# A change to a kernel

A Trainium2 kernel in raw Bass. Each change is traced through the code before it is run; then its result is given, and at the end why.

## The inputs

From the reference program:

~~~python
kernel_name = 'mk_prb_d2_jaxref_r8_0c3c84'
~~~

The reference program's inputs, by name, type and shape:

~~~text
L0_attn_x: float32 [8, 512, 128]
L0_attn_Q: float32 [64, 128, 16]
L0_attn_K: float32 [64, 128, 16]
L0_attn_V: float32 [64, 128, 16]
L0_attn_W: float32 [128, 64, 16]
L0_ffn_router_weight: float32 [32, 128]
L0_ffn_e_score_bias: float32 [32]
L0_ffn_gate_up_proj: float32 [32, 128, 128]
L0_ffn_down_proj: float32 [32, 128, 64]
L0_ffn_shared_gate_w: float32 [128, 128]
L0_ffn_shared_up_w: float32 [128, 128]
L0_ffn_shared_down_w: float32 [128, 128]
L1_attn_norm_w: float32 [128]
L1_attn_Wq: float32 [128, 128]
L1_attn_Wk: float32 [128, 64]
L1_attn_Wv: float32 [128, 64]
L1_attn_Wo: float32 [128, 128]
L1_attn_gate: float32 []
L1_attn_log_temperature: float32 []
L1_ffn_qweights: int32 [6, 128, 128]
L1_ffn_scales: float32 [6, 128, 8]
L1_ffn_biases: float32 [6, 128]
L1_ffn_lora_a: float32 [6, 32, 128]
L1_ffn_lora_b: float32 [6, 128, 32]
L1_ffn_ln_gamma: float32 [3, 128]
L1_ffn_ln_beta: float32 [3, 128]
~~~

## The kernel

This version passes the check below. Parts that the changes do not touch are left out, as marked.

~~~python
from contextlib import ExitStack
import concourse.bass as bass
from concourse import mybir
F32 = mybir.dt.float32
F32R = mybir.dt.float32r
BF16 = mybir.dt.bfloat16
I32 = mybir.dt.int32
U32 = mybir.dt.uint32
ACT = mybir.ActivationFunctionType
ALU = mybir.AluOpType
AX = mybir.AxisListType.X
P = 128
B, T, D = 8, 512, 128
TILES = T // P
H0, DQ = 16, 64
PAIRS = H0 // 2
E, I, TOPK = 32, 64, 6
UNITS = 1 + E // 2
H1, KV1, HD1 = 4, 2, 32
# ... lines 20 to 31 left out
G = 4
ROUNDS0 = B * PAIRS
# ... lines 34 to 37 left out
NCH = len(CHUNKS)
SCORE_BANK = [0, 2, 4]
SCORE_COL = {3: 0, 2: 0, 0: 384, 1: 0}
TURNS = 5
VHALVES = H0 * DQ // 512
FILLS = TILES * VHALVES
RROWS = 3
# ... lines 45 to 61 left out
def build(nc, a, out_dram):
    with ExitStack() as ctx:
# ... lines 64 to 67 left out
        x_all = sb("x_all", [P, B, TILES, D])
# ... lines 69 to 74 left out
        pt1 = sb("pt1", [P, 2, TILES, TILES, P])
# ... lines 76 to 88 left out
        wo1 = sb("wo1", [P, D])
# ... lines 90 to 97 left out
        ident = sb("ident", [P, P])
# ... lines 99 to 118 left out
        rrow = sb("rrow", [P, RROWS, T])
        pt = sb("pt", [P, 2, TILES, TILES, P])
# ... lines 121 to 133 left out
        spread = crow[:, 0, :].rearrange("p (t d) -> p t d", d=D)
# ... lines 135 to 139 left out
        ss1 = sb("ss1", [P, G, TILES * (H1 + KV1)])
        rn1 = sb("rn1", [P, G, TILES * (H1 + KV1)])
        with ExitStack() as first:
            gu_hi = first.enter_context(nc.sbuf_tensor("gu_hi", [P, UNITS, 2 * P], F32R))
            with ExitStack() as raw:
                gu_raw = raw.enter_context(nc.sbuf_tensor("gu_raw", [P, UNITS, 2 * P], F32))
            gu_lo = first.enter_context(nc.sbuf_tensor("gu_lo", [P, UNITS, 2 * P], F32R))
# ... lines 147 to 150 left out
        flat_pt = pt[:, :, :, :, :].rearrange("p h j t q -> p (h j t q)")
        flat_yt = yt[:, :, :].rearrange("p n t -> p (n t)")
        flat_crow = crow[:, :, :].rearrange("p n t -> p (n t)")
        flat_rrow = rrow[:, :, :].rearrange("p n t -> p (n t)")
# ... lines 155 to 163 left out
        xn1 = [rows(room[g][:, 0:T]) for g in range(G)]
        ht = [room[g][:, T:2 * T] for g in range(G)]
        gt = [room[g][:, 2 * T:3 * T] for g in range(G)]
        zn = [rows(room[g][:, 3 * T:4 * T]) for g in range(G)]
        qkv1 = [rows(room[g][:, 4 * T:6 * T]) for g in range(G)]
        kn1 = [rows(room[g][:, 6 * T:7 * T]) for g in range(G)]
        y1t = [room[g][:, 7 * T:8 * T] for g in range(G)]
        QK = (H1 + KV1) * HD1
        sq1 = [rows(room[g][:, 6 * T:6 * T + TILES * QK]) for g in range(G)]
        psum = ctx.enter_context(nc.psum_tensor("psum", [P, 8, 512], F32))
        bank = [psum[:, i, :] for i in range(8)]
        TURN_BANK0 = [7, 2, 3, 5, 4]
        TURN_BANK0_FIRST = [6, 2, 3, 5, 4]
# ... lines 177 to 182 stand in the diff
        SUMS = bank[5]
        ACC = bank[7]
        def rows_bank(b):
            return bank[7]
        WEIGHTS_BANK = bank[6]
        UNIT_BANKS = [bank[0:2], bank[2:4]]
        def qk_banks(n):
            if n < ROUNDS0 and n % PAIRS < 3:
                return [(bank[4], bank[5]), (bank[6], bank[5]), (bank[7], bank[6])][n % PAIRS]
            if n >= ROUNDS0 and (n - ROUNDS0) % G == 1:
                return bank[4], bank[5]
            return bank[6], bank[7]
        def logits_bank(b):
# ... lines 196 to 203 stand in the diff
        wqkv_loaded = [sem(f"wqkv_loaded{i}") for i in range(3)]
        router_loaded = sem("router_loaded")
        gu_loaded = sem("gu_loaded")
        lora_loaded = sem("lora_loaded")
        w1_loaded = sem("w1_loaded")
        w1_taken = sem("w1_taken")
        w_loaded = sem("w_loaded")
        ident_ready = sem("ident_ready")
# ... lines 212 to 253 left out
        exp1_done = [[sem(f"exp1_done{c}{h}") for h in range(2)] for c in range(NCH)]
        turned1 = [sem(f"turned1_{s}") for s in range(TURNS)]
        pt1_ready = [sem(f"pt1_ready{s}") for s in range(TURNS)]
        spread_ready = sem("spread_ready")
        sums_turned = sem("sums_turned")
        rrow_ready = sem("rrow_ready")
# ... lines 260 to 263 left out
        y_divided = sem("y_divided")
        y_done = sem("y_done")
        y_ready = sem("y_ready")
# ... lines 267 to 280 left out
        rows_done = sem("rows_done")
        rows_ready = sem("rows_ready")
# ... lines 283 to 319 left out
        GROUPS = B // G
# ... lines 321 to 347 left out
        def _(sp):
            def load_x(b):
                sp.dma_start(x_all[:, b, :, :], x_v[b, :, :, :]).then_inc(x_loaded[b], 16)
# ... lines 351 to 376 left out
            def spread_sums0(b, p):
                n = b * PAIRS + p
                if n >= RROWS:
                    sp.wait_ge(y_divided, n - RROWS + 1)
                for h in range(2):
                    sp.dma_start(rrow[h * DQ:(h + 1) * DQ, n % RROWS, :], sums[b, p, h, :].partition_broadcast(DQ)).then_inc(rrow0_loaded[n % RROWS], 16)
            for b in range(B):
# ... lines 384 to 389 left out
                for u in range(2, UNITS):
# ... lines 391 to 394 left out
                    if b == 0:
                        sp.wait_ge(y_done, PAIRS)
                        if u == 2:
                            for dst, src in lora_loads:
                                sp.dma_start(dst, src).then_inc(lora_loaded, 16)
                if b == 0:
                    sp.wait_ge(hm_ready, UNITS - 1)
                    sp.wait_ge(y_divided, PAIRS)
                    for dst, src in w1_loads:
                        sp.dma_start(dst, src).then_inc(w1_loaded, 16)
                    sp.wait_ge(lin_ready, 1)
            for b in range(B - 1):
# ... lines 407 to 413 stand in the diff
        @block.gpsimd
        def _(pool):
            setup = Chain(pool, pool_setup, 0)
            pool.memset(mhalf[:, :], -0.5).then_inc(pool_setup, 1)
            setup.n += 1
            setup.step(pool.memset(ident[:, :], 0.0))
            pool.affine_select(out=ident[:, :], in_=ident[:, :], compare_op=ALU.not_equal, fill=1.0, base=0,
                               pattern=[[-1, P]], channel_multiplier=1).then_inc(ident_ready, 1)
            def inv_sqrt0(b):
                s = slice(b * TILES, (b + 1) * TILES)
                pool.wait_ge(var_ready, b + 2)
                pool.tensor_tensor(rstd[:, s], var[:, s], mhalf[:, s], ALU.pow).then_inc(rstd_ready, 1)
            def causal_pieces(later, hide, k):
                for h in range(P // k):
                    rows_h = slice(h * k, (h + 1) * k)
# ... lines 429 to 434 left out
            for half in range(2):
                s = slice(half * TILES // 2, (half + 1) * TILES // 2)
                pool.wait_ge(var_ready, half + 1)
# ... lines 438 to 440 left out
            def spread_sums1(n):
                pool.wait_ge(rinv_ready, ROUNDS0 + 2 * n + 2)
                if n:
                    pool.wait_ge(sums_turned, n)
                heads = rinv1[:, :].rearrange("p (h t) -> p t h", h=H1)
                pool.tensor_copy(spread[:, :, :].rearrange("p t (h m) -> p t h m", h=H1),
                                 heads.unsqueeze(3).to_broadcast([P, TILES, H1, HD1])).then_inc(spread_ready, 1)
            def divide_pair(b, p):
                n = b * PAIRS + p
                pool.wait_ge(rrow0_loaded[n % RROWS], 32 * (n // RROWS + 1))
                pool.wait_ge(y_ready, n + 1)
                pool.tensor_tensor(yt[:, p, :], yt[:, p, :], rrow[:, n % RROWS, :], ALU.mult).then_inc(y_divided, 1)
# ... lines 453 to 480 left out
            def second_layer_weights():
# ... lines 482 to 487 left out
                pool.tensor_tensor(lin[:, :, :], lin[:, :, :], wf, ALU.add).then_inc(lin_ready, 1)
# ... lines 489 to 510 left out
            for q in range(GROUPS):
                n0 = q * G
                def inv_sqrt(k, g):
# ... lines 514 to 516 left out
                    pool.tensor_tensor(nmr[:, s], nmean[:, s], rstd[:, s], ALU.mult).then_inc(nmr_ready, 1)
                def add_rows1(g):
                    pool.wait_ge(tr1_done[g], q + 1)
                    pool.tensor_tensor(xn1[g], xn1[g], x_all[:, n0 + g, :, :], ALU.add).then_inc(xr_ready[g], 1)
                def inv_norms(g, half):
                    c = slice(half * TILES // 2 * (H1 + KV1), (half + 1) * TILES // 2 * (H1 + KV1))
                    pool.wait_ge(ss1_ready, n0 + g + 1)
                    pool.tensor_tensor(rn1[:, g, c], ss1[:, g, c], mhalf[:, 0:TILES // 2 * (H1 + KV1)], ALU.pow).then_inc(rn1_ready, 1)
# ... lines 525 to 572 left out
                for g in range(G):
# ... lines 574 to 576 left out
                    if g < G - 1:
                        pool.wait_ge(rrow_ready, n0 + g + 1)
                        pool.wait_ge(y_ready, copied1(n0 + g + 1))
                        pool.tensor_tensor(y1t[g], y1t[g], rrow[:, 0, :], ALU.mult).then_inc(y_divided, 1)
        @block.scalar
        def _(act):
# ... lines 583 to 586 left out
            def high_wqkv(i):
                ab, pairs = WQKV_PIECES[i]
                act.wait_ge(wqkv_loaded[i], 16)
                act.activation(wqkv_hi[:, ab, pairs, :], wqkv_raw[:, ab, pairs, :], ACT.Copy).then_inc(wqkv_hi_ready, 1)
            high_wqkv(0)
            for half in range(2):
                c = slice(half * T // 2, (half + 1) * T // 2)
                act.wait_ge(tr_done, half + 1)
                act.activation(xt_hi[:, 0, c], bank[4 + half][:, 0:T // 2], ACT.Copy).then_inc(xt_hi_ready, 1)
            act.wait_ge(router_loaded, 32)
            act.activation(rw_hi, rw_raw, ACT.Copy).then_inc(rw_hi_ready, 1)
            high_wqkv(1)
            def split_gu(k):
                u = GU_PIECES[k]
                act.wait_ge(gu_loaded, 16)
                act.activation(gu_hi[:, u, :], gu_raw[:, u, :], ACT.Copy).then_inc(gu_hi_ready, 1)
            def second_layer_weights():
                act.wait_ge(w_loaded, W_LOADS)
                act.activation(wqkv1[:, :], wqkv1[:, :], ACT.Copy, scale=norm_w[:, 0:1])
                act.activation(wo1[:, :], wo1[:, :], ACT.Copy, scale=gate1[:, 0:1]).then_inc(act_setup, 1)
                act.wait_ge(lora_done, 1)
                act.activation(lora[:, 0:512], bank[4], ACT.Copy).then_inc(lora_taken, 1)
                act.activation(lora[:, 512:NLIN * D], bank[5][:, 0:NLIN * D - 512], ACT.Copy).then_inc(lora_taken, 1)
# ... lines 610 to 612 left out
            def copy_xt(b):
                act.wait_ge(tr_done, b + 2)
                act.activation(xt_hi[:, b % 2, :], bank[4], ACT.Copy).then_inc(xt_hi_ready, 1)
# ... lines 616 to 631 left out
            def take_values(b, fills):
                for f in fills:
                    t, half = f // VHALVES, f % VHALVES
                    act.wait_ge(v_done, b * FILLS + f + 1)
                    act.activation(v_all[:, t, half * 512:(half + 1) * 512], bank[4 + f % 2], ACT.Copy).then_inc(v_taken, 1)
            def round_q(n, scale):
                act.wait_ge(qk_done, n * 2 + 1)
                act.activation(qk_hi[:, n % 2, 0, :], qk_banks(n)[0], ACT.Copy, scale=scale).then_inc(qk_hi_ready, 1)
            def round_k(n):
                act.wait_ge(qk_done, n * 2 + 2)
                act.activation(qk_hi[:, n % 2, 1, :], qk_banks(n)[1], ACT.Copy).then_inc(qk_hi_ready, 1)
            def take_tile1(rnd):
                act.wait_ge(turned, turn_count(rnd, 4))
                act.activation(pt[:, :, 0:2, 1, :], turn_bank(rnd, 4).rearrange("p (h j q) -> p h j q", h=2, q=P), ACT.Copy).then_inc(pt4_ready, 1)
            def exps1(k, c, h):
# ... lines 647 to 649 left out
                if c == 0 and k >= 2:
                    act.wait_ge(rinv_ready, ROUNDS0 + k - 1)
# ... lines 652 to 655 left out
                last.then_inc(exp1_done[c][h], 1)
            def take_tile1_1(k):
                act.wait_ge(turned1[4], k + 1)
                act.activation(turned_rows1(k)[:, :, 0:2, 1, :], turn_bank1(k, 4).rearrange("p (h j q) -> p h j q", h=2, q=P), ACT.Copy).then_inc(pt1_ready[4], 1)
            def take_sums1(n):
                act.wait_ge(sums_turned, n + 1)
                act.wait_ge(y_divided, ROUNDS0 + n)
                act.activation(rrow[:, 0, :], SUMS, ACT.Copy).then_inc(rrow_ready, 1)
            def take_sums0(b):
                act.wait_ge(rinv0_turned, b + 1)
                act.activation(rinv0_rows, SUMS[0:PAIRS * 2 * TILES, 0:P], ACT.Copy).then_inc(rinv0_copied, 1)
            def copy_y(n):
                act.wait_ge(y_done, n + 1)
                act.activation(yt[:, n % PAIRS, :], bank[6], ACT.Copy).then_inc(y_ready, 1)
            def high_part(n, u):
# ... lines 671 to 676 left out
                act.activation(hm_hi[u % 3], sg[u % 3], ACT.Copy).then_inc(hi_ready, 1)
            def copy_acc(b):
                act.wait_ge(acc_done, b + 1)
                act.activation(acc_cols, ACC, ACT.Copy).then_inc(acc_copied, 1)
# ... lines 681 to 685 left out
            def copy_combt(b):
                act.wait_ge(combt_done, b + 1)
                act.activation(combt, WEIGHTS_BANK[:, 0:P], ACT.Copy).then_inc(combt_ready, 1)
            def first_layer(b):
# ... lines 690 to 693 left out
                for p in range(PAIRS):
# ... lines 695 to 716 left out
                    if b == 0 and p >= PAIRS - len(DOWN_PIECES):
                        u = DOWN_PIECES[p - PAIRS + len(DOWN_PIECES)]
                        act.wait_ge(w_loaded, W_LOADS)
                        act.activation(down_hi[:, u, :], down_raw[:, u, :], ACT.Copy).then_inc(down_hi_ready, 1)
                    if b == 0 and p < len(GU_PIECES):
                        split_gu(p)
                    if b == 0 and p == len(GU_PIECES):
                        act.wait_ge(w_loaded, W_LOADS)
                        act.activation(w_out0[:, :, :], w_out0[:, :, :], ACT.Copy, scale=OUT0).then_inc(act_setup, 1)
                for u in range(UNITS):
# ... lines 727 to 729 left out
                    if b == B - 1:
                        if u in ROWS1_AFTER:
                            act.wait_ge(y_done, ROUNDS0)
# ... lines 733 to 749 left out
            def take_ht(q, g, first=0):
                act.wait_ge(tr1_done[g], q + 1)
                act.activation(ht[g], bank[first + g], ACT.Copy).then_inc(ht_ready[g], 1)
            def norm_rows1(n0, g):
                act.wait_ge(x1_rstd_ready, n0 + g + 1)
                for t in range(TILES):
                    k = (n0 + g) * TILES + t
                    last = act.activation(xn1[g][:, t, :], x_all[:, n0 + g, t, :], ACT.Identity, scale=rstd[:, k:k + 1], bias=nmr[:, k:k + 1])
                last.then_inc(row1_ready[g], 1)
# ... lines 759 to 765 left out
            for q in range(GROUPS):
# ... lines 767 to 826 left out
                def copy_y1(g):
                    act.wait_ge(y_done, ROUNDS0 + n0 + g + 1)
                    act.activation(y1t[g], bank[6], ACT.Copy).then_inc(y_ready, 1)
                exps1(2 * n0, 0, 0)
                exps1(2 * n0, 0, 1)
                round_q(ROUNDS0 + n0 + 1, 1.0)
                round_k(ROUNDS0 + n0 + 1)
                for g in range(G):
                    ka = 2 * (n0 + g)
                    kb = ka + 1
                    if g:
                        take_tile1_1(ka - 1)
                        if g + 1 < G:
                            round_k(ROUNDS0 + n0 + g + 1)
# ... lines 841 to 844 left out
                    exps1(kb, 0, 1)
                    exps1(kb, 0, 0)
# ... lines 847 to 850 left out
                    exps1(kb, 1, 0)
                    exps1(kb, 1, 1)
                    exps1(kb, 2, 0)
                    exps1(kb, 2, 1)
                    if g + 1 < G:
                        exps1(kb + 1, 0, 0)
                        exps1(kb + 1, 0, 1)
                    if g + 2 < G:
                        round_q(ROUNDS0 + n0 + g + 2, 1.0)
                take_tile1_1(2 * (n0 + G) - 1)
# ... lines 861 to 866 stand in the diff
        @block.vector
        def _(dve):
            chain = Chain(dve, dve_chain, 0)
            def stats0(b):
                dve.wait_ge(x_loaded[b], 16)
                for t in range(TILES):
                    last = dve.bn_stats(stats[:, b * TILES + t, :], x_all[:, b, t, :])
                chain.step(last)
            def variances0(b):
                s = slice(b * TILES, (b + 1) * TILES)
# ... lines 877 to 879 left out
                dve.tensor_scalar(var[:, s], mv[:, s, 1], EPS, None, ALU.add).then_inc(var_ready, 1)
            def norm_tile(b, t, dst):
                return dve.tensor_scalar(dst[:, t, :], x_all[:, b, t, :], mv_b[:, b, t, 0:1], rstd_b[:, b, t:t + 1], ALU.subtract, ALU.mult)
# ... lines 883 to 903 left out
            def take_logits(b):
# ... lines 905 to 909 left out
                dve.tensor_tensor(rl[:, :, :], rl[:, :, :], lg[:, :, 0, :], ALU.add).then_inc(logits_taken, 1)
                dve.wait_ge(logits_taken, b + 1)
                chain.step(dve.tensor_reduce(sm, rl[:, :, :], AX, ALU.max, negate=True))
                dve.tensor_tensor(rl[:, :, :], rl[:, :, :], over_experts(sm), ALU.add).then_inc(rl_ready, 1)
# ... lines 914 to 936 left out
            def route_divide():
                chain.step(dve.reciprocal(ri, sm))
                dve.tensor_tensor(comb_et, comb[:, :, :], over_experts(ri), ALU.mult).then_inc(comb_ready, 1)
# ... lines 940 to 954 left out
            def rest_q(n, scale):
                dve.wait_ge(qk_hi_ready, n * 2 + 1)
                dve.scalar_tensor_tensor(qk_lo[:, n % 2, 0, :], qk_banks(n)[0], scale, qk_hi[:, n % 2, 0, :].bitcast(F32),
                                         ALU.mult, ALU.subtract).then_inc(qk_lo_ready, 1)
# ... lines 959 to 961 left out
            def take_turned(rnd, steps):
                for s in steps:
                    dve.wait_ge(turned, turn_count(rnd, s))
                    dve.tensor_copy(pt[:, s % 2, :, 3 - s // 2, :], turn_bank(rnd, s).rearrange("p (j q) -> p j q", q=P)).then_inc(pt_ready, 1)
# ... lines 966 to 976 left out
            def take_turned1(k, steps):
                for s in steps:
                    dve.wait_ge(turned1[s], k + 1)
                    dve.tensor_copy(turned_rows1(k)[:, s % 2, :, 3 - s // 2, :], turn_bank1(k, s).rearrange("p (j q) -> p j q", q=P)).then_inc(pt1_ready[s], 1)
# ... lines 981 to 986 left out
            def invert_sums1(k):
                if k % 2 == 0 and k:
                    dve.wait_ge(spread_ready, k // 2)
                for c in range(NCH):
                    for h in range(2):
                        dve.wait_ge(exp1_done[c][h], k + 1)
                dve.reciprocal(rinv1[:, k % 2 * 2 * TILES:(k % 2 + 1) * 2 * TILES], rsum[:, k % 2, :]).then_inc(rinv_ready, 1)
            def first_variances(half):
# ... lines 995 to 998 left out
                dve.tensor_scalar(var[:, s], mv[:, s, 1], EPS, None, ALU.add).then_inc(var_ready, 1)
# ... lines 1000 to 1004 left out
            for half in range(2):
                c = slice(half * T // 2, (half + 1) * T // 2)
                dve.wait_ge(xt_hi_ready, half + 1)
                dve.tensor_tensor(xt_lo[:, 0, c], bank[4 + half][:, 0:T // 2], xt_hi[:, 0, c].bitcast(F32), ALU.subtract).then_inc(xt_lo_ready, 1)
# ... lines 1009 to 1015 left out
            def gate(n, u):
                dve.wait_ge(silu_done, n + 1)
                dve.tensor_tensor(sg[u % 3], sg[u % 3], UNIT_BANKS[u % 2][1], ALU.mult).then_inc(su_done, 1)
# ... lines 1019 to 1021 left out
            def hidden(b, u):
# ... lines 1023 to 1025 left out
                dve.tensor_tensor(sg[u % 3], sg[u % 3], crow[:, m % CROWS, :], ALU.mult).then_inc(hm_ready, 1)
            def add_rows(b):
                dve.wait_ge(acc_turned, b + 1)
                x = x_all[:, b, :, :].rearrange("p t d -> p (t d)")
                dve.tensor_tensor(x, x, rows_bank(b), ALU.add).then_inc(x1_ready, 1)
# ... lines 1031 to 1074 left out
            def row_stats(b, src, out_sem):
# ... lines 1076 to 1083 left out
                dve.tensor_scalar(var[:, s], mv[:, s, 1], EPS, None, ALU.add).then_inc(out_sem, 1)
            def norm_rows1(n0, g):
                dve.wait_ge(x1_rstd_ready, n0 + g + 1)
                for t in range(TILES):
                    k = (n0 + g) * TILES + t
                    last = dve.tensor_scalar(xn1[g][:, t, :], x_all[:, n0 + g, t, :], mv[:, k, 0:1], rstd[:, k:k + 1], ALU.subtract, ALU.mult)
                last.then_inc(row1_ready[g], 1)
# ... lines 1091 to 1098 left out
            for q in range(GROUPS):
# ... lines 1100 to 1105 left out
                def add_hidden(k, g):
                    dve.wait_ge(f_done, (q * (BLOCKS - 1) + k) * G + g + 1)
                    dve.scalar_tensor_tensor(ht[g], bank[g], bias_col[:, 2 * k + 1:2 * k + 2], ht[g], ALU.add, ALU.add).then_inc(h_ready, 1)
                def take_ffn(g):
# ... lines 1110 to 1112 left out
                    dve.tensor_tensor(x, x, bank[g], ALU.add).then_inc(ffn_ready, 1)
# ... lines 1114 to 1134 left out
                rest_k(ROUNDS0 + n0)
# ... lines 1136 to 1145 left out
                rest_q(ROUNDS0 + n0 + 1, 1.0)
                rest_k(ROUNDS0 + n0 + 1)
                def add_attention(g, n0=n0):
                    dve.wait_ge(rows_done, n0 + g + 1)
                    dve.tensor_tensor(x_all[:, n0 + g, :, :].rearrange("p t d -> p (t d)"), rows1_bank(g), xn1[g].rearrange("p t d -> p (t d)"),
                                      ALU.add).then_inc(rows_ready, 1)
                for g in range(G):
                    ka = 2 * (n0 + g)
                    kb = ka + 1
                    if g:
                        take_turned1(ka - 1, [2])
                        if g + 1 < G:
                            rest_q(ROUNDS0 + n0 + g + 1, 1.0)
                        row_maxima1(ka, 1)
                    row_maxima1(ka, 2)
                    if g == 0:
                        take_turned1(ka, [1, 0])
                    elif g + 1 < G:
                        rest_k(ROUNDS0 + n0 + g + 1)
                    row_maxima1(kb, 0)
                    if g:
                        take_turned1(ka, [1, 0])
                    take_turned1(ka, [2, 3] if g else [3, 2])
                    invert_sums1(ka)
# ... lines 1170 to 1175 stand in the diff
                        dve.wait_ge(rows_ready, n0 + 1)
                        norm_rows1(n0 + G, 0)
                    if g:
                        add_attention(g - 1)
                    elif q == 0:
                        add_rows(B - 1)
                    take_turned1(kb, [1])
                    invert_sums1(kb)
                    take_turned1(kb, [3])
                    if q == 0 and 0 < g < G - 1:
# ... lines 1186 to 1206 stand in the diff
                    stats1(q + 1, 0, 0)
                dve.wait_ge(y_done, ROUNDS0 + n0 + G)
                dve.wait_ge(rrow_ready, n0 + G)
                dve.tensor_tensor(y1t[G - 1], bank[6], rrow[:, 0, :], ALU.mult).then_inc(y_divided, 1)
                if q + 1 < GROUPS:
                    stats1(q + 1, 0, 1)
                add_attention(G - 1)
                if q + 1 < GROUPS:
                    dve.wait_ge(rows_ready, n0 + G)
                    norm_rows1(n0 + G, G - 1)
                    stats1(q + 1, 0, 2)
        @block.tensor
        def _(pe):
            mm = nc.tensor.matmul
            K = dict(skip_group_check=True)
            def transpose_rows(dst, src):
                for t in range(TILES):
                    last = nc.tensor.transpose(dst[:, t * P:(t + 1) * P], src[:, t, :], ident[:, :])
                return last
            pe.wait_ge(ident_ready, 1)
            def keep_at_work(times):
                for _ in range(times):
                    mm(bank[0][:, 0:P], ident[:, :], ident[:, :], start=True, stop=True)
            keep_at_work(WARM)
            def add_lora():
                pe.wait_ge(lora_loaded, 16 * len(lora_loads))
                o = psum[:, 4:6, :].rearrange("p b n -> p (b n)")
                for i in range(NLIN):
                    last = mm(o[:, i * D:(i + 1) * D], la[:, i, :], lb[:, i, :], start=True, stop=True)
# ... lines 1236 to 1241 left out
            def project_values(b, fills):
                for f in fills:
                    t, half = f // VHALVES, f % VHALVES
# ... lines 1245 to 1254 left out
            def score_products(rnd, c, masked=False):
                hi, lo = qk_hi[:, rnd % 2, :, :], qk_lo[:, rnd % 2, :, :]
# ... lines 1257 to 1274 left out
            def product1(k, c, t, part):
                hi, lo = qk_hi[:, k // 2 % 2, :, :], qk_lo[:, k // 2 % 2, :, :]
# ... lines 1277 to 1297 left out
            def turn1(k, s):
                blocks(turn_bank1(k, s), s).then_inc(turned1[s], 1)
# ... lines 1300 to 1309 left out
            def turn_sums1(n):
                pe.wait_ge(spread_ready, n + 1)
                transpose_rows(SUMS, spread).then_inc(sums_turned, 1)
            def turn_sums0(b):
                pe.wait_ge(rinv_ready, (b + 1) * PAIRS)
                pe.wait_ge(pt_ready, (b + 1) * PAIRS * (TURNS - 1))
                nc.tensor.transpose(SUMS[0:PAIRS * 2 * TILES, 0:P], rinv0[:, :], ident[:, :]).then_inc(rinv0_turned, 1)
            def weigh_values(Y, heads, m):
                for k in range(TILES):
                    first = max(k, 1)
# ... lines 1320 to 1326 left out
                last.then_inc(y_done, 1)
            def weigh_pair(n):
                p = n % PAIRS
                pe.wait_ge(pt4_ready, n + 1)
                pe.wait_ge(pt_ready, (n + 1) * (TURNS - 1))
# ... lines 1332 to 1341 left out
            def unit_down(b, u):
# ... lines 1343 to 1349 left out
                split_matmul(nc, ACC, (down_hi[:, u, :], down_lo[:, u, :]), (hm_hi[u % 3], hm_lo[u % 3]), u == 0, False, **K).then_inc(down_done, 1)
            def project_out(b, i):
                pe.wait_ge(y_divided, b * PAIRS + 2 * i + 2)
# ... lines 1353 to 1360 left out
            def turn_rows(q, g, first=0):
                pe.wait_ge(row1_ready[g], q + 1)
                transpose_rows(bank[first + g], xn1[g]).then_inc(tr1_done[g], 1)
# ... lines 1364 to 1385 left out
            def turn_weights(b):
                pe.wait_ge(comb_ready, b + 1)
                nc.tensor.transpose(WEIGHTS_BANK[:, 0:P], rexp[:, :, :].rearrange("p t e -> p (t e)"), ident[:, :]).then_inc(combt_done, 1)
# ... lines 1389 to 1391 left out
            def score_group(n):
                p = n % PAIRS
                if p:
                    pe.wait_ge(pt_ready, (n - 1) * (TURNS - 1) + 3)
# ... lines 1396 to 1408 left out
                if p:
                    pe.wait_ge(pt_ready, n * (TURNS - 1))
# ... lines 1411 to 1415 left out
            def slot(n):
# ... lines 1417 to 1434 left out
                if p < PAIRS - 2:
                    if p:
                        pe.wait_ge(y_ready, n)
# ... lines 1438 to 1440 left out
                    pe.wait_ge(pt_ready, n * (TURNS - 1) + 1)
                    project_qk(n + 2, [1])
                else:
                    pe.wait_ge(y_ready, n)
                    turn_weights(b)
                    if b:
                        pe.wait_ge(pt_ready, n * (TURNS - 1) + 1)
# ... lines 1448 to 1469 left out
            def units(b):
# ... lines 1471 to 1477 left out
                pe.wait_ge(pt_ready, n * (TURNS - 1) + 3)
                project_unit(b, 1)
                pe.wait_ge(y_ready, n)
                weigh_pair(n)
                turn_sums0(b)
                for u in range(2, UNITS):
                    project_unit(b, u)
                    if b < B - 1:
# ... lines 1486 to 1489 left out
                        if u == QK_AFTER:
                            pe.wait_ge(y_ready, n + 1)
# ... lines 1492 to 1498 left out
                    elif u in TURN1_AFTER:
# ... lines 1500 to 1502 left out
                        if g == 2:
                            pe.wait_ge(y_ready, ROUNDS0)
# ... lines 1505 to 1525 left out
            def lin_in(q, k, g):
                if k:
                    pe.wait_ge(h_ready, (q * (BLOCKS - 1) + k - 1) * G + g + 1)
                else:
                    pe.wait_ge(ht_ready[g], q + 1)
                mm(bank[g], bias_on[0:96, :], bias_bf[0:96, 2 * k, :].unsqueeze(1).to_broadcast([96, TILES, D]), start=True, stop=False, **K)
                for t in range(TILES):
                    last = mm(bank[g][:, t * P:(t + 1) * P], ht[g][:, t * P:(t + 1) * P], lin[:, 2 * k, :], start=False, stop=True, **K)
                last.then_inc(lin_done, 1)
# ... lines 1535 to 1539 left out
            lin_in(0, 0, 0)
            unit_down(B - 1, UNITS - 2)
            lin_in(0, 0, 1)
            project_out(B - 1, 1)
            lin_in(0, 0, 2)
            unit_down(B - 1, UNITS - 1)
            project_out(B - 1, 2)
            for q in range(GROUPS):
                n0 = q * G
                def turn_q(g):
                    pe.wait_ge(qkn_ready, n0 + g + 1)
                    transpose_rows(qk_banks(ROUNDS0 + n0 + g)[0], qkv1[g][:, :, 0:H1 * HD1]).then_inc(qk_done, 1)
                def turn_k(g):
                    transpose_rows(qk_banks(ROUNDS0 + n0 + g)[1], kn1[g]).then_inc(qk_done, 1)
                def weigh_batch(g):
                    v1 = (H1 + KV1) * HD1
                    for s in range(TURNS):
# ... lines 1557 to 1579 stand in the diff
                        pe.wait_ge(qkv1_ready, n0 + g)
                    elif q == 0:
                        pe.wait_ge(acc_copied, B)
                    else:
                        pe.wait_ge(y_divided, ROUNDS0 + n0)
                        pe.wait_ge(rows_ready, n0 - 1)
                    o = psum[:, 6:8, :].rearrange("p b n -> p (b n)")
                    for t in range(TILES):
                        last = mm(o[:, t * QKV1:(t + 1) * QKV1], ht[g][:, t * P:(t + 1) * P], wqkv1[:, :], start=True, stop=True)
                    last.then_inc(qkv1_done, 1)
                def turn_norm(k, g):
# ... lines 1591 to 1594 left out
                    elif q and g:
                        pe.wait_ge(rrow_ready, n0)
                    for t in range(TILES):
                        pe.wait_ge(zn_ready, ((q * BLOCKS + k) * G + g) * TILES + t + 1)
                        last = nc.tensor.transpose(bank[4 + g % 2][:, t * P:(t + 1) * P], zn[g][:, t, :], ident[:, :])
                    last.then_inc(znt_done, 1)
                def lin_out(k, g):
                    pe.wait_ge(gt_ready, (q * BLOCKS + k) * G + g + 1)
                    if k < BLOCKS - 1:
                        mm(bank[g], lin[:, 2 * k + 1, :], gt[g], start=True, stop=True).then_inc(f_done, 1)
                        return
                    mm(bank[g], bias_on[0:96, :], bias_bf[0:96, NLIN - 1, :].unsqueeze(1).to_broadcast([96, TILES, D]), start=True, stop=False, **K)
                    for t in range(TILES):
                        c = slice(t * P, (t + 1) * P)
                        mm(bank[g][:, c], ht[g][:, c], ident[:, :], is_transpose=True, start=False, stop=False, **K)
                        last = mm(bank[g][:, c], gt[g][:, c], lin[:, NLIN - 1, :], start=False, stop=True, **K)
                    last.then_inc(ffn_done, 1)
                turn_norm(0, 0)
                if q == 0:
# ... lines 1614 to 1619 left out
                    lin_in(q, 0, 3)
                else:
# ... lines 1622 to 1624 left out
                    turn_rows(q, 3)
                project_qkv(1)
                if q:
                    lin_in(q, 0, 3)
                    turn_norm(0, 2)
                lin_out(0, 1)
                lin_in(q, 1, 0)
# ... lines 1632 to 1634 left out
                lin_in(q, 1, 1)
# ... lines 1636 to 1638 left out
                lin_in(q, 1, 2)
                lin_out(1, 0)
                lin_in(q, 1, 3)
# ... lines 1642 to 1644 left out
                lin_in(q, 2, 0)
                lin_out(1, 1)
                turn_norm(1, 2)
                turn_k(0)
                lin_in(q, 2, 1)
                turn_norm(1, 3)
                lin_out(1, 2)
                lin_out(1, 3)
                def output_rows(g, n0=n0):
                    pe.wait_ge(rrow_ready, n0 + g + 1)
                    pe.wait_ge(y_divided, ROUNDS0 + n0 + g + 1)
                    for t in range(TILES):
# ... lines 1657 to 1669 stand in the diff
                turn_norm(2, 1)
                pe.wait_ge(qk_lo_ready, (ROUNDS0 + n0) * 2 + 2)
                tile_products1(2 * n0, 0, 3)
                masks1(2 * n0, 0).then_inc(scored1[0], 1)
                lin_out(2, 0)
                lin_out(2, 1)
                turn_norm(2, 2)
                turn_norm(2, 3)
# ... lines 1678 to 1686 left out
                for h in range(2):
                    pe.wait_ge(exp1_done[0][h], 2 * n0 + 1)
                tile_products1(2 * n0, 2, 1)
                masks1(2 * n0, 2).then_inc(scored1[2], 1)
                def first_pair(k):
                    for g in range(2, G):
                        pe.wait_ge(ffn_ready, n0 + g + 1)
                    turn1(k, 1)
                    turn1(k, 0)
                    pe.wait_ge(qk_lo_ready, (ROUNDS0 + n0 + 1) * 2 + 2)
                    tile_products1(k + 1, 0, 3)
                    masks1(k + 1, 0).then_inc(scored1[0], 1)
                    pe.wait_ge(exp1_done[1][1], k + 1)
                    turn1(k, 3)
                    pe.wait_ge(exp1_done[1][0], k + 1)
                    turn1(k, 2)
                    for h in range(2):
                        pe.wait_ge(exp1_done[2][h], k + 1)
                    turn1(k, 4)
                def even_pair(k, g):
                    pe.wait_ge(pt1_ready[1], k)
                    pe.wait_ge(pt1_ready[3], k)
                    masks1(k, 1, True)
                    for h in range(2):
                        pe.wait_ge(exp1_done[0][h], k + 1)
                    products_beside(k).then_inc(scored1[1], 1)
                    pe.wait_ge(pt1_ready[2], k)
                    pe.wait_ge(pt1_ready[4], k)
# ... lines 1715 to 1717 left out
                    if g + 1 < G:
                        pe.wait_ge(qk_lo_ready, (ROUNDS0 + n0 + g + 1) * 2 + 1)
                    weigh_batch(g - 1)
                    pe.wait_ge(exp1_done[1][1], k + 1)
                    turn1(k, 1)
                    if g + 1 < G:
                        pe.wait_ge(qk_lo_ready, (ROUNDS0 + n0 + g + 1) * 2 + 2)
                    else:
                        pe.wait_ge(rows_ready, n0 + g - 1)
                    turn1(k, 3)
                    pe.wait_ge(exp1_done[1][0], k + 1)
                    turn1(k, 0)
                    for h in range(2):
                        pe.wait_ge(exp1_done[2][h], k + 1)
                    turn1(k, 2)
                    turn_sums1(n0 + g - 1)
                def odd_pair(k, g):
                    pe.wait_ge(pt1_ready[0], k)
                    pe.wait_ge(pt1_ready[1], k)
                    masks1(k, 1, True)
                    if g + 1 < G:
                        pe.wait_ge(qk_lo_ready, (ROUNDS0 + n0 + g + 1) * 2 + 2)
                        if g:
                            for h in range(2):
                                pe.wait_ge(exp1_done[0][h], k + 1)
                        else:
                            pe.wait_ge(pt1_ready[2], k)
                            pe.wait_ge(pt1_ready[3], k)
# ... lines 1746 to 1749 left out
                    if g:
                        pe.wait_ge(pt1_ready[2], k)
                        pe.wait_ge(rrow_ready, n0 + g)
                    else:
                        for h in range(2):
                            pe.wait_ge(exp1_done[0][h], k + 1)
                    tile_products1(k, 2, 1)
                    masks1(k, 2).then_inc(scored1[2], 1)
                    if g + 1 < G:
                        masks1(k + 1, 0).then_inc(scored1[0], 1)
                    if g:
                        pe.wait_ge(pt1_ready[3], k)
                        turn1(k - 1, 4)
                        pe.wait_ge(y_ready, copied1(n0 + g - 1))
# ... lines 1764 to 1769 stand in the diff
                    elif q == 0:
                        pe.wait_ge(pt1_ready[4], k)
                        turn_acc(B - 1)
                    pe.wait_ge(exp1_done[1][0], k + 1)
                    turn1(k, 1)
                    if g + 2 < G:
                        pe.wait_ge(pt1_ready[0], k + 1)
                        turn_q(g + 2)
                    pe.wait_ge(exp1_done[1][1], k + 1)
                    turn1(k, 3)
                    if g + 2 < G:
                        if g:
                            pe.wait_ge(rows_ready, n0 + g)
                        elif q == 0:
                            pe.wait_ge(x1_ready, B)
                        else:
                            pe.wait_ge(pt1_ready[4], k)
                        turn_k(g + 2)
                    for h in range(2):
                        pe.wait_ge(exp1_done[2][h], k + 1)
                    turn1(k, 4)
                    turn1(k, 2)
                for g in range(G):
                    k = 2 * (n0 + g)
                    if g:
                        even_pair(k, g)
                    else:
                        first_pair(k)
# ... lines 1798 to 1816 stand in the diff
    from concourse import mybir as _mybir
    from concourse.bass_utils import run_bass_kernel_spmd as _run
    g = {k: _np.asarray(v) for k, v in inputs.items()}
    def heads_first(w):
        return w.transpose(1, 2, 0).reshape(D, H0 * DQ)
    gu = g["L0_ffn_gate_up_proj"].reshape(E // 2, 2, 2, I, D)
    gu = gu.transpose(4, 0, 2, 1, 3).reshape(D, E // 2, 2 * P)
    shared = _np.concatenate([g["L0_ffn_shared_gate_w"], g["L0_ffn_shared_up_w"]], 0).T.reshape(D, 1, 2 * P)
    dn = g["L0_ffn_down_proj"].transpose(0, 2, 1).reshape(E // 2, P, D).transpose(1, 0, 2)
    shared_dn = g["L0_ffn_shared_down_w"].T.reshape(P, 1, D)
    lay = {
# ... lines 1828 to 1830 left out
        "router": g["L0_ffn_router_weight"].T,
# ... lines 1832 to 1836 left out
        "wo1": g["L1_attn_Wo"],
# ... lines 1838 to 1843 left out
        "bias_col": g["L1_ffn_biases"].T,
        "bias_row": g["L1_ffn_biases"],
        "ln_g": g["L1_ffn_ln_gamma"].T,
        "ln_b": g["L1_ffn_ln_beta"].T,
# ... lines 1848 to 1858 left out
~~~

## The check

Each version is built for the chip and then run in the instruction-level simulator with its race detector on. The run must end, and the outputs must be finite and agree with the reference within bounds. A version can fail by a data race, a semaphore race, a deadlock, NaN or inf, wrong values, a read of memory that it has not written, or a refusal by the build. The simulator fills memory that was never written with NaN and refuses most reads of bytes that still belong to an earlier tile. The race detector takes semaphore waits and drains, with what follows from them, as order. Queue order serves between TensorE's matmuls and transposes, except in the row-tile case below; on another engine it does not order a compute instruction's write after an earlier compute instruction's read, whatever the distance. It also counts as data races, when nothing orders them, two engines on one PSUM bank and 32-partition quadrant, reads included; two matmuls from different row tiles of one tiling mode into one bank and quadrant; and two Pool instructions in which different Q7 cores both read or both write the same 16 partitions, the cores being counted from each operand's start partition. A wait on an engine's compute instruction covers its earlier compute instructions. Most reads of SBUF or PSUM bytes last written under another tensor's name are refused, padding included.

## Change 1, to the kernel above

~~~diff
--- before.py
+++ after.py
@@ -177,6 +177,8 @@
         def turn_bank(n, s):
             return bank[(TURN_BANK0 if n % PAIRS else TURN_BANK0_FIRST)[s]]
         def turn_bank1(k, s):
+            if k == 2 * B - 1:
+                return bank[[6, 0, 1, 2, 3][s]]
             if k % 2:
                 return bank[[6, 2, 4, 3, 5][s]]
             return bank[([2, 3, 4, 7, 7] if k % (2 * G) else [2, 3, 0, 1, 7])[s]]
@@ -196,8 +198,9 @@
             return bank[5] if b else bank[7]
         def rows1_bank(g):
             return bank[3] if g == G - 1 else bank[7]
-        def last_banks(half):
-            return (bank[0], bank[2]) if half else (bank[6], bank[3])
+        LAST_Y_BANKS = [bank[6], bank[0]]
+        LAST_ROWS_BANKS = [bank[1], bank[4]]
+        LAST_TILES = [(2, 4), (0, 2)]
         def copied1(n):
             return ROUNDS0 + n - n // G
         x_loaded = [sem(f"x_loaded{i}") for i in range(B)]
@@ -407,7 +410,7 @@
                 sp.wait_ge(rows_ready, b + 1)
                 sp.dma_start(out_v[b, :, :, :], x_all[:, b, :, :]).then_inc(stored, 16)
             for half in range(2):
-                t = slice(half * TILES // 2, (half + 1) * TILES // 2)
+                t = slice(*LAST_TILES[half])
                 sp.wait_ge(rows_ready, B + half)
                 sp.dma_start(out_v[B - 1, :, t, :], x_all[:, B - 1, t, :]).then_inc(stored, 16)
             sp.wait_ge(stored, 16 * (B + 1))
@@ -861,6 +864,14 @@
                 if q + 1 < GROUPS:
                     load_table(ACT.Gelu)
                     take_ht(q + 1, 0)
+                if q + 1 == GROUPS:
+                    first, second = (slice(lo * P, hi * P) for lo, hi in LAST_TILES)
+                    act.wait_ge(y_done, ROUNDS0 + B)
+                    act.activation(y1t[G - 1][:, first], LAST_Y_BANKS[0][:, first], ACT.Copy).then_inc(y_ready, 1)
+                    act.wait_ge(sums_turned, B)
+                    act.wait_ge(y_divided, ROUNDS0 + B - 1)
+                    act.activation(rrow[:, 0, second], SUMS[:, second], ACT.Copy).then_inc(rrow_ready, 1)
+                    break
                 take_sums1(n0 + G - 1)
                 if q + 1 < GROUPS:
                     take_ht(q + 1, 1)
@@ -1170,6 +1181,11 @@
                     row_maxima1(kb, 1)
                     row_maxima1(kb, 2)
                     take_turned1(kb, [0])
+                    if kb == 2 * B - 1:
+                        take_turned1(kb, [1, 2, 3])
+                        invert_sums1(kb)
+                        add_attention(g - 1)
+                        break
                     if g + 1 < G:
                         row_maxima1(kb + 1, 0)
                     elif q + 1 < GROUPS:
@@ -1186,21 +1202,23 @@
                         b = B - 3 + g
                         dve.wait_ge(x1_ready, b + 1)
                         row_stats(b, x_all[:, b, :, :], x1_var_ready)
+                if q + 1 == GROUPS:
+                    x, past = (v.rearrange("p t d -> p (t d)") for v in (x_all[:, B - 1, :, :], xn1[G - 1]))
+                    cols = [slice(lo * P, hi * P) for lo, hi in LAST_TILES]
+                    y = y1t[G - 1]
+                    dve.wait_ge(sums_turned, B)
+                    dve.wait_ge(y_ready, copied1(B) + 1)
+                    dve.tensor_tensor(y[:, cols[0]], y[:, cols[0]], SUMS[:, cols[0]], ALU.mult).then_inc(y_divided, 1)
+                    dve.wait_ge(y_done, ROUNDS0 + B + 1)
+                    dve.wait_ge(rrow_ready, B)
+                    dve.tensor_tensor(y[:, cols[1]], LAST_Y_BANKS[1][:, cols[1]], rrow[:, 0, cols[1]], ALU.mult).then_inc(y_divided, 1)
+                    for half, c in enumerate(cols):
+                        dve.wait_ge(rows_done, n0 + G + half)
+                        dve.tensor_tensor(x[:, c], LAST_ROWS_BANKS[half][:, c], past[:, c], ALU.add).then_inc(rows_ready, 1)
+                    break
                 take_turned1(2 * (n0 + G) - 1, [2])
-                if q + 1 < GROUPS:
-                    dve.wait_ge(rows_ready, n0 + 2)
-                    norm_rows1(n0 + G, 1)
-                if q + 1 == GROUPS:
-                    dve.wait_ge(rrow_ready, n0 + G)
-                    halves = [slice(h * T // 2, (h + 1) * T // 2) for h in range(2)]
-                    for h, c in enumerate(halves):
-                        dve.wait_ge(y_done, ROUNDS0 + n0 + G + h)
-                        dve.tensor_tensor(y1t[G - 1][:, c], last_banks(h)[0][:, c], rrow[:, 0, c], ALU.mult).then_inc(y_divided, 1)
-                    x, past = (v.rearrange("p t d -> p (t d)") for v in (x_all[:, B - 1, :, :], xn1[G - 1]))
-                    for h, c in enumerate(halves):
-                        dve.wait_ge(rows_done, n0 + G + h)
-                        dve.tensor_tensor(x[:, c], last_banks(h)[1][:, c], past[:, c], ALU.add).then_inc(rows_ready, 1)
-                    break
+                dve.wait_ge(rows_ready, n0 + 2)
+                norm_rows1(n0 + G, 1)
                 if q + 1 < GROUPS:
                     dve.wait_ge(rows_ready, n0 + G - 1)
                     norm_rows1(n0 + G, G - 2)
@@ -1557,23 +1575,15 @@
                         pe.wait_ge(pt1_ready[s], 2 * (n0 + g) + 2)
                     weigh_values(bank[6],
                                  [((pt, pt1)[j][:, h, :, :, :], lambda k, c=v1 + j * HD1: qkv1[g][:, k, c:c + HD1]) for j in range(2) for h in range(2)], HD1)
-                def weigh_last(g):
+                def weigh_tile(half, t, keys):
                     v1 = (H1 + KV1) * HD1
-                    for s in range(TURNS):
-                        pe.wait_ge(pt1_ready[s], 2 * (n0 + g) + 2)
-                    heads = [((pt, pt1)[j][:, h, :, :, :], v1 + j * HD1) for j in range(2) for h in range(2)]
-                    for half in range(2):
-                        Y = last_banks(half)[0]
-                        for k in range(2 * half + 2):
-                            lo, hi = max(k, 1, 2 * half), 2 * half + 2
-                            for i, (rows_t, c) in enumerate(heads):
-                                last = mm(Y[i * HD1:(i + 1) * HD1, lo * P:hi * P], qkv1[g][:, k, c:c + HD1], rows_t[:, k, lo:hi, :].rearrange("p t q -> p (t q)"),
-                                          start=(k == 0), stop=(k == 2 * half + 1), tile_position=(0, i * HD1), **K)
-                        if half == 0:
-                            for i, (rows_t, c) in enumerate(heads):
-                                last = mm(Y[i * HD1:(i + 1) * HD1, 0:P], qkv1[g][:, 0, c:c + HD1], rows_t[:, 3, 2, :], start=False, stop=True,
-                                          tile_position=(0, i * HD1), **K)
-                        last.then_inc(y_done, 1)
+                    for k in keys:
+                        for i in range(H1):
+                            c = v1 + i // 2 * HD1
+                            rows_t = (pt, pt1)[i // 2][:, i % 2, :, :, :]
+                            last = mm(LAST_Y_BANKS[half][i * HD1:(i + 1) * HD1, t * P:(t + 1) * P], qkv1[G - 1][:, k, c:c + HD1],
+                                      rows_t[:, k, t, :] if t else rows_t[:, 3, 2, :], start=(k == 0), stop=(k == t), tile_position=(0, i * HD1), **K)
+                    return last
                 def project_qkv(g):
                     pe.wait_ge(ht_ready[g], q + 1)
                     if g:
@@ -1657,13 +1667,37 @@
                         c = slice(t * P, (t + 1) * P)
                         last = mm(rows1_bank(g)[:, c], y1t[g][:, c], wo1[:, :], start=True, stop=True)
                     last.then_inc(rows_done, 1)
-                def last_rows(g):
-                    for half in range(2):
-                        pe.wait_ge(y_divided, ROUNDS0 + n0 + g + 1 + half)
-                        for t in range(2 * half, 2 * half + 2):
-                            c = slice(t * P, (t + 1) * P)
-                            last = mm(last_banks(half)[1][:, c], y1t[g][:, c], wo1[:, :], start=True, stop=True)
-                        last.then_inc(rows_done, 1)
+                def last_rows(half):
+                    pe.wait_ge(y_divided, ROUNDS0 + B + half)
+                    lo, hi = LAST_TILES[half]
+                    for t in range(lo, hi):
+                        c = slice(t * P, (t + 1) * P)
+                        last = mm(LAST_ROWS_BANKS[half][:, c], y1t[G - 1][:, c], wo1[:, :], start=True, stop=True)
+                    last.then_inc(rows_done, 1)
+                def finish(k):
+                    turn1(k, 1)
+                    pe.wait_ge(pt1_ready[4], k)
+                    output_rows(G - 2)
+                    pe.wait_ge(exp1_done[1][0], k + 1)
+                    turn1(k, 2)
+                    pe.wait_ge(pt1_ready[0], k + 1)
+                    pe.wait_ge(pt1_ready[1], k + 1)
+                    weigh_tile(0, 3, range(0, 2))
+                    pe.wait_ge(exp1_done[1][1], k + 1)
+                    turn1(k, 3)
+                    weigh_tile(0, 3, range(2, 4))
+                    for h in range(2):
+                        pe.wait_ge(exp1_done[2][h], k + 1)
+                    turn1(k, 4)
+                    pe.wait_ge(pt1_ready[2], k + 1)
+                    pe.wait_ge(pt1_ready[3], k + 1)
+                    weigh_tile(0, 2, range(3)).then_inc(y_done, 1)
+                    weigh_tile(1, 0, range(1))
+                    turn_sums1(B - 1)
+                    pe.wait_ge(pt1_ready[4], k + 1)
+                    weigh_tile(1, 1, range(2)).then_inc(y_done, 1)
+                    last_rows(0)
+                    last_rows(1)
                 lin_in(q, 2, 2)
                 lin_in(q, 2, 3)
                 turn_norm(2, 0)
@@ -1764,6 +1798,9 @@
                     for h in range(2):
                         pe.wait_ge(exp1_done[0][h], k + 1)
                     turn1(k, 0)
+                    if k == 2 * B - 1:
+                        finish(k)
+                        return
                     if g:
                         pe.wait_ge(pt1_ready[4], k)
                         output_rows(g - 1)
@@ -1798,19 +1835,17 @@
                     odd_pair(k + 1, g)
                 if q + 1 < GROUPS:
                     turn_rows(q + 1, 0)
+                if q + 1 == GROUPS:
+                    break
                 pe.wait_ge(pt1_ready[4], 2 * (n0 + G))
                 turn_sums1(n0 + G - 1)
-                if q + 1 < GROUPS:
-                    turn_rows(q + 1, 1)
-                    lin_in(q + 1, 0, 0)
-                    weigh_batch(G - 1)
-                    turn_rows(q + 1, 2)
-                    lin_in(q + 1, 0, 1)
-                    output_rows(G - 1)
-                    lin_in(q + 1, 0, 2)
-                else:
-                    weigh_last(G - 1)
-                    last_rows(G - 1)
+                turn_rows(q + 1, 1)
+                lin_in(q + 1, 0, 0)
+                weigh_batch(G - 1)
+                turn_rows(q + 1, 2)
+                lin_in(q + 1, 0, 1)
+                output_rows(G - 1)
+                lin_in(q + 1, 0, 2)
 def kernel(**inputs):
     import numpy as _np
     import concourse.bacc as _bacc
~~~

### Trace

1. Hunks in diff order.
 - `turn_bank1`: k = 15 gets banks [6, 0, 1, 2, 3] for turns 0 to 4.
 - `last_banks` is replaced by `LAST_Y_BANKS` (6, 0), `LAST_ROWS_BANKS` (1, 4) and `LAST_TILES` (2, 4), (0, 2).
 - SP: the two last stores now take tiles 2–3 first, then 0–1.
 - ACT, q = 1: copies half of bank 6 to `y1t[3]` (`y_ready`), copies half of `SUMS` (bank 5) to `rrow` (`rrow_ready`), then breaks.
 - DVE at kb = 15: takes turns 1, 2, 3, inverts sums, adds attention, breaks. The tail multiplies half of `y1t[3]` by `SUMS`, multiplies bank 0 by `rrow`, then adds banks 1 and 4.
 - PE: `weigh_last` becomes `weigh_tile`; `last_rows` takes one half; new `finish`; `odd_pair` returns after it; the q = 1 tail breaks early.

2. Numbers. B = 8, G = 4, ROUNDS0 = 64. At the end q = 1, n0 = 4, g = 3, k = 15. `copied1(8)` = 64 + 8 - 2 = 70. `y_done` is 71 after `weigh_batch(2)`, and the two new increments make 72 and 73. ACT waits for 72 and DVE for 73, which match. `y_divided` is 64 after layer 0, 68 after q = 0, and 71 after Pool's three of q = 1. DVE adds 72 and 73, the values `last_rows` awaits.

3. Do the turn banks overwrite live scores? `turn1(15, 1)` writes bank 0. The lines just before it wait `exp1_done[0][h]` for 16, and `masks1(k + 1, 0)` is skipped at g = 3. The score layout is in left-out lines; `SCORE_BANK = [0, 2, 4]` suggests chunk 0 in banks 0 and 1, chunk 1 in 2 and 3, chunk 2 in 4 and 5. On that reading bank 1 is free by the same wait, bank 2 by `exp1_done[1][0]`, and bank 3 by `exp1_done[1][1]`. No fault is visible.

4. Is bank 6 safe for `weigh_tile(0, 3, range(0, 2))`? It held turn 0, read by DVE in `take_turned1(kb, [0])`. The wait `pt1_ready[0], k + 1` precedes the matmuls.
 The even-head rows in `pt` come from k = 14. `odd_pair` waits `pt1_ready[0..3]` for 15 and `finish` waits `pt1_ready[4]` for 15, so they are written.

5. Does a later `start` erase a partial sum? Tile 3 starts at k = 0, and keys 2 and 3 are added before `weigh_tile(0, 2, ...)` issues its own start. The Trainium skill's PSUM page says a first matmul clears the bits of the bank over its quadrants, not the data. Tile 3 is complete then, so its data survives. In bank 0, tile 0 is a single matmul per head and is complete before tile 1 starts. The intervening `turn1(k, 3)` goes to bank 2. The four heads use distinct 32-partition column tiles. Accumulation is sound.

6. Bank 0 for the second half: turn 1 was read by DVE, closed by `pt1_ready[1], k + 1`. Bank 1 for `last_rows(0)`: turn 2 was read by DVE, closed by `pt1_ready[2], k + 1`. Bank 4 for `last_rows(1)`: both chunk 2 exponentials are waited for before `turn1(k, 4)`. Each of these has its line.

7. Could the new order deadlock? PE runs `output_rows(2)` after `turn1(15, 1)`; it needs `rrow_ready` 7 and `y_divided` 71, both from batch 6 work, and `odd_pair` had already waited `rrow_ready, n0 + g` = 7. Turns 2, 3 and 4 need only ACT exponentials and DVE takes. `turn_sums1(7)` needs `spread_ready` 8, which needs `rinv_ready` 80, from `invert_sums1(15)`. DVE reaches that after turns 1, 2 and 3, all issued earlier on PE. The following `add_attention(2)` needs `rows_done` 7 from `output_rows(2)`, also earlier. No cycle appears in the printed lines.

8. Does writing `SUMS` collide with earlier readers? The read by `take_sums1(6)` is ordered by `rrow_ready` 7, and the score exponentials by `exp1_done[2][h]` at 16. Turn 4 now sits in bank 3. The write is clear.

9. Who reads bank 5 after `sums_turned` reaches 8? Two engines do.
 - DVE: `dve.wait_ge(sums_turned, B)`, `dve.wait_ge(y_ready, copied1(B) + 1)`, then `tensor_tensor(y[:, cols[0]], y[:, cols[0]], SUMS[:, cols[0]], ...)`, columns 256 to 511.
 - ACT: copies bank 6 with `y_ready` to 71, then `act.wait_ge(sums_turned, B)`, `act.wait_ge(y_divided, ROUNDS0 + B - 1)`, then copies `SUMS[:, second]`, columns 0 to 255.
 Both cover all 128 partitions, so all four quadrants of bank 5.

10. Is there an order between the two reads? From DVE to ACT the candidate is `y_divided`. ACT awaits 64 + 8 - 1 = 71, already reached by Pool's division of batch 6; DVE's multiply makes 72, so ACT need not wait for it. From ACT to DVE the candidate is `y_ready` 71, which comes from the bank 6 copy, an instruction before the `SUMS` copy on ACT. A wait on that increment covers earlier ACT work only. `rrow_ready` 8 does follow the `SUMS` copy, but DVE awaits it after the multiply. Nothing orders the pair. The disjoint columns do not help: the PSUM page says two engines in the same bank and quadrant collide, reads against reads included and disjoint columns too.

11. The remaining places. `rrow[:, 0, second]` is rewritten after Pool's read, by `y_divided` 71, and read by DVE after `rrow_ready` 8. Each DVE multiply has one PSUM input. `rows_ready` reaches 7, 8 and 9, and SP awaits 8 and 9. `stored` totals 16 × 9, as awaited. The removed DVE waits all served code dropped for the last group.

12. Weighing. Counts, banks and accumulation hold in the printed lines. The one fault is the unordered ACT and DVE reads of bank 5. It does not depend on the schedule, since no semaphore joins the two reads in either direction. The forecast is that the race detector reports a PSUM bank conflict near the end of the run.

Verdict before the run: it fails with a data race (chance of passing: 5 in 100).

### Result

The version failed with a data race.

~~~text
PsumBankConflict: PSUM bank conflict (core 0): DVE READ(psum) and the earlier Activation READ(psum) both use PSUM bank 5, partitions 0-31, and nothing orders them: the earlier instruction is Activation instruction #1523 and engine DVE is only synchronized with Activation instructions through #1522.
Prior Instruction I-4633 : ACT Activation wait:S[y_divided]>=71 out=[dt.float32@rrow_set:[[1536, 128], [1, 256]]] in=[dt.float32@psum_set+2560:[[4096, 128], [1, 256]], 0, 1, 0] func=ActivationFunctionType.Copy  update:S[rrow_ready]++1
Current Instruction I-8210 : DVE TensorTensor wait:S[y_ready]>=71 out=[dt.float32@yt_set+3840:[[4096, 128], [1, 256]]] in=[dt.float32@yt_set+3840:[[4096, 128], [1, 256]], dt.float32@psum_set+2816:[[4096, 128], [1, 256]]] op=AluOpType.mult  update:S[y_divided]++1
~~~

## Trying a fix

Step 10 found it: DVE's multiply waits `y_ready` 71, which the message counts as Activation #1522; the `SUMS` copy is #1523, released by `y_divided` 71. The change's `ROUNDS0 + B - 1` must become `ROUNDS0 + B`: one raised count keeps DVE first, without a new semaphore.

~~~diff
--- before.py
+++ after.py
@@ -870,5 +870,5 @@
                     act.activation(y1t[G - 1][:, first], LAST_Y_BANKS[0][:, first], ACT.Copy).then_inc(y_ready, 1)
                     act.wait_ge(sums_turned, B)
-                    act.wait_ge(y_divided, ROUNDS0 + B - 1)
+                    act.wait_ge(y_divided, ROUNDS0 + B)
                     act.activation(rrow[:, 0, second], SUMS[:, second], ACT.Copy).then_inc(rrow_ready, 1)
                     break
~~~

Count 72 needs Pool's 71 and DVE's first multiply, so ACT reads bank 5 after DVE and still rewrites `rrow` after Pool. No cycle arises: that multiply needs only `sums_turned` 8 and `y_ready` 71, and increment 73 follows `rrow_ready` 8. The remaining risk is a hidden fault in the tail, which the first run did not reach: banks 0, 1 and 4 or the last stores. The printed waits cover these, so a pass is likely. Chance of passing: 90 in 100.

The patched version passed the check.

The run confirms that `y_divided` 72 orders DVE's read of bank 5 before ACT's, with no deadlock or later fault; the patched version was not run on a chip. The patch cures the fault. It fixes DVE first and gives up only an overlap of the two reads, which one bank forbids. "Pool's 71" is inexact: one of those 71 increments is DVE's own, for batch 3. The first run also reached part of the tail: the `SUMS` copy in its message awaits `sums_turned` 8, which PE signals after it has issued turns 1 to 4 and `weigh_tile(1, 0, range(1))` into bank 0. No other place needs mending in the printed lines.

## Why change 1 failed

The rule comes from the Trainium skill's PSUM page: two engines may not use one bank and quadrant unordered, reads included. The earlier kernel was safe there: ACT alone read `SUMS`, and DVE read `rrow` after `rrow_ready`. A chip is exposed too: that page measured such reads colliding, with an error and mostly wrong data when they overlap. Overlap here is possible, since both reads await `sums_turned` 8; neither version was run on a chip.

The trace in hindsight. The forecast was right, by the right cause. Steps 9 and 10 decided it, and both hold. The columns agree as well: 2560 is the start of bank 5 and 2816 is 256 further.

Step 4 has false words: "The even-head rows in `pt`". `(pt, pt1)[i // 2]` puts heads 0 and 1 in `pt`, heads 2 and 3 in `pt1`. The waits it cites stand.

Step 3, and with it bank 4 in step 6, rested on the left-out score layout. The pass of the patched version, which keeps those banks, settles them for the simulator, as it does the counts and deadlock of steps 2 and 7.

To carry over. When a change splits the evacuation of one PSUM bank between ScalarE and VectorE within the same 32-partition quadrant, look for a semaphore that follows one engine's read and precedes the other's; disjoint columns do not separate them, and a wait on the instruction before the read does not cover the read.
